# A change to a kernel

A Trainium2 kernel in raw Bass. Each change is traced through the code before it is run; then its result is given, and at the end why.

## The inputs

The reference program's inputs, by name, type and shape:

~~~text
x: float32 [10000, 512]
src: int32 [5000]
dst: int32 [5000]
edge_attr_64: float32 [5000, 64]
L0_gnn_W_e: float32 [64, 512]
L0_gnn_b_e: float32 [512]
L0_gnn_W1: float32 [512, 1024]
L0_gnn_b1: float32 [1024]
L0_gnn_g1: float32 [1024]
L0_gnn_beta1: float32 [1024]
L0_gnn_W2: float32 [1024, 512]
L0_gnn_b2: float32 [512]
L0_gnn_g2: float32 [512]
L0_gnn_beta2: float32 [512]
L0_gnn_eps: float32 []
L0_ffn_controller: float32 [512, 16, 4]
L0_ffn_f1: float32 [512, 16, 4, 32]
L0_ffn_f2: float32 [16, 4, 32, 512]
~~~

## The kernel

This version passes the check below. Parts that the changes do not touch are left out, as marked.

~~~python
import numpy as np
import concourse.bass as bass
from concourse import mybir
from contextlib import ExitStack
F32 = mybir.dt.float32
F32R = mybir.dt.float32r
I32 = mybir.dt.int32
ALU = mybir.AluOpType
ACT = mybir.ActivationFunctionType
AX = mybir.AxisListType
N, H = 10000, 512
E, ED = 5000, 64
P = 128
KH = H // P
# ... lines 15 to 25 stand in the diff
RT = CW // SUB
GT = 16
NE, NS, FF = 16, 4, 32
ES = NE * NS
GB = P // GT
TB = 8
BW = TB * P
NB = -(-N // BW)
F2P = 4
QB = ES // GT
UB = 3
def wait_apart(eng, met, *waits):
    found = [(sem, value if isinstance(value, int) else eng.to_reg(value)) for sem, value in waits]
    eng.wait_ge(*met)
    for sem, value in found:
        eng.wait_ge(sem, value)
def edge_aggregate(nc, sem, psum, ident, x, src, dst, edge_attr, W_e, b_e, agg, W1, w1, vectors, vec):
# ... lines 43 to 121 stand in the diff
                sp.dma_start(web[0:ED, :], W_e).then_inc(wld, 16)
                sp.dma_start(web[ED:ED + 1, :], b_e.rearrange("(a n) -> a n", a=1)).then_inc(wld, 16)
                sp.wait_ge(const, 1)
                for i, (c0, c1) in enumerate(pieces):
# ... lines 126 to 135 stand in the diff
                            for name in ("b1", "g1", "beta1", "b2", "g2", "beta2"):
                                sp.dma_start(vec[name][:, :], vectors[name].rearrange("(m p) -> p m", p=P)).then_inc(vld, 16)
                        sp.dma_start(vec["eps"][:, :], vectors["eps"].rearrange("(a n) -> a n", a=1).to_broadcast([P, 1]))\
# ... lines 139 to 282 stand in the diff
                pe.wait_ge(wld, 32)
                pe.wait_ge(const, CONST)
                embed(0, 0)
                turns(pe, turn)
def split_weight(dve, whole, hi, lo, hi_done, lo_done, k):
    nc_v = dve
    nc_v.tensor_copy(hi[:, k, :], whole[:, k, :]).then_inc(hi_done, 1)
    dve.wait_ge(hi_done, k + 1)
    nc_v.tensor_tensor(lo[:, k, :], whole[:, k, :], hi[:, k, :].bitcast(F32), ALU.subtract).then_inc(lo_done, 1)
def product(nc, out, w_hi, w_lo, a_hi, a_lo, chunks, m, ready=None):
    cols = slice(m * P, (m + 1) * P)
    for k in range(chunks):
        if ready:
            ready(k)
        nc.tensor.matmul(out, w_hi[:, k, cols], a_hi[:, k, :], start=(k == 0), stop=False)
        nc.tensor.matmul(out, w_hi[:, k, cols], a_lo[:, k, :], start=False, stop=False)
        last = nc.tensor.matmul(out, w_lo[:, k, cols], a_hi[:, k, :], start=False, stop=(k == chunks - 1))
    return last
def gnn_up(nc, sem, psum, ident, mhalf, x, agg, w1, vec, h1T, stats1, W2, w2):
    with ExitStack() as ctx:
        def sb(name, shape, dt=F32):
            return ctx.enter_context(nc.sbuf_tensor(name, shape, dt))
        whi, wlo = w1["hi"], w1["lo"]
        b1c, epsc, ope = vec["b1"], vec["eps"], sb("one_plus_eps", [P, 1])
        xt = [sb(f"xt{i}", [P, SUB, H]) for i in range(2)]
        at = [sb(f"at{i}", [P, SUB, H]) for i in range(2)]
        ht = sb("ht", [P, SUB, H])
        st = sb("st", [P, SUB, 6])
        mv = sb("mv", [P, SUB, 2])
        ve, rs, rse = sb("ve", [P, SUB]), sb("rs", [P, SUB]), sb("rse", [P, SUB])
        hhi = [sb(f"hhi{i}", [P, KH, CW], F32R) for i in range(2)]
        hlo = [sb(f"hlo{i}", [P, KH, CW], F32R) for i in range(2)]
        h1o = [sb(f"h1o{i}", [P, KF, CW]) for i in range(2)]
        tb, mb = psum[0:KH], psum[4:8]
        w2ld, w2h, w2l = sem("w2_loaded"), sem("w2_hi_done"), sem("w2_lo_done")
        ldx = [sem(f"x_agg_loaded{i}") for i in range(2)]
        sto = [sem(f"h1_stored{i}") for i in range(2)]
        bst, bag, vpe, rst, rsd = sem("xstats"), sem("xmeanvar"), sem("xvar_eps"), sem("xrstd"), sem("xrstd_eps")
        opr = sem("ope_ready")
        nrm, hrd = sem("x_normalized"), sem("h_ready")
        tpr, hir, lor = sem("h_transposed"), sem("h_hi_ready"), sem("h_lo_ready")
        mmr, evr, str_ = sem("h1_psum"), sem("h1_evicted"), sem("h1_stats")
        def span(c):
            return bass.ds(c * CW, CW)
        def chunks(eng, body):
            body(1, 1)
            body(2, 0)
            with eng.Fori(1, (NCH - 2) // 2) as it:
                body(it * 2 + 1, 1)
                body(it * 2 + 2, 0)
            body(NCH - 1, 1)
        def static(c, least):
            return isinstance(c, int) and c < least
        with nc.Block() as block:
            @block.sync
            def _(sp):
                def load(c, b):
                    if not static(c, 2):
                        sp.wait_ge(hrd, (c - 1) * SUB)
                    rows = x[span(c), :].rearrange("(j p) h -> p j h", p=RT)
                    sp.dma_start(xt[b][0:RT, :, :], rows).then_inc(ldx[b], 16)
                    rows = agg[span(c), :].rearrange("(j p) h -> p j h", p=RT)
                    sp.dma_start(at[b][0:RT, :, :], rows).then_inc(ldx[b], 16)
                def store(c, b):
                    sp.wait_ge(evr, (c + 1) * KF)
                    sp.dma_start(h1T[:, :, span(c)].rearrange("m p n -> p m n"), h1o[b][:, :, :]).then_inc(sto[b], 16)
                load(0, 0)
                load(1, 1)
                sp.dma_start(w2["whole"][:, :, :], W2.rearrange("(k p) n -> p k n", p=P)).then_inc(w2ld, 16)
                load(2, 0)
                store(0, 0)
                with sp.Fori(0, (NCH - 4) // 2) as it:
                    load(it * 2 + 3, 1)
                    store(it * 2 + 1, 1)
                    load(it * 2 + 4, 0)
                    store(it * 2 + 2, 0)
                load(NCH - 1, 1)
# ... lines 360 to 365 left out
            def _(pool):
                def root(c, b):
                    pool.wait_ge(vpe, c + 1)
                    nc.gpsimd.tensor_tensor(rs[0:RT, :], ve[0:RT, :], mhalf[0:RT, 0:SUB], ALU.pow).then_inc(rst, 1)
                root(0, 0)
                def body(c, b):
                    root(c, b)
                    if isinstance(c, int) and c <= 2:
# ... lines 374 to 377 left out
                        for k in half:
                            pool.wait_ge(w2h, k + 1)
                            nc.gpsimd.tensor_tensor(w2["lo"][:, k, :], w2["whole"][:, k, :],
                                                    w2["hi"][:, k, :].bitcast(F32), ALU.subtract).then_inc(w2l, 1)
# ... lines 382 to 384 left out
            def _(dve):
                nc.vector.tensor_scalar_add(ope[:, :], epsc[:, :], 1.0).then_inc(opr, 1)
                dve.wait_ge(opr, 1)
                def prepare(c, b):
                    if b == 0:
                        dve.wait_ge(ldx[0], (c // 2 + 1) * 32 if isinstance(c, int) else (c + 2) * 16)
                    else:
                        dve.wait_ge(ldx[1], (c + 1) * 16)
                    for j in range(SUB):
                        nc.vector.bn_stats(st[0:RT, j, :], xt[b][0:RT, j, :]).then_inc(bst, 1)
                    for j in range(SUB):
                        wait_apart(dve, (opr, 1), (bst, c * SUB + j + 1))
                        nc.vector.bn_aggr(mv[0:RT, j, :], st[0:RT, j, :]).then_inc(bag, 1)
                    dve.wait_ge(bag, c * SUB + SUB)
                    nc.vector.tensor_scalar_add(ve[0:RT, :], mv[0:RT, :, 1], EPS).then_inc(vpe, 1)
                    dve.wait_ge(rst, c + 1)
                    nc.vector.tensor_scalar(rse[0:RT, :], rs[0:RT, :], ope[0:RT, 0:1], None, ALU.mult).then_inc(rsd, 1)
                    dve.wait_ge(rsd, c + 1)
                    if not static(c, 1):
                        dve.wait_ge(tpr, c * KH)
                    for j in range(SUB):
                        nc.vector.tensor_scalar(ht[0:RT, j, :], xt[b][0:RT, j, :], mv[0:RT, j, 0:1], rse[0:RT, j:j + 1],
                                                ALU.subtract, ALU.mult).then_inc(nrm, 1)
                    for j in range(SUB):
                        dve.wait_ge(nrm, c * SUB + j + 1)
                        nc.vector.tensor_tensor(ht[0:RT, j, :], ht[0:RT, j, :], at[b][0:RT, j, :], ALU.add).then_inc(hrd, 1)
                def low(c, b):
                    if not static(c, 2):
                        dve.wait_ge(mmr, (c - 1) * KF)
                    for k in range(KH):
                        dve.wait_ge(hir, c * KH + k + 1)
                        nc.vector.tensor_tensor(hlo[b][:, k, :], tb[k][:, 0:CW], hhi[b][:, k, :].bitcast(F32),
                                                ALU.subtract).then_inc(lor, 1)
                def stats(c, b, m0, m1):
                    for m in range(m0, m1):
                        dve.wait_ge(evr, c * KF + m + 1)
                        nc.vector.bn_stats(stats1[:, m, bass.ds(c * 6, 6)], h1o[b][:, m, :]).then_inc(str_, 1)
# ... lines 422 to 432 left out
            def _(act):
                def high(c, b):
                    if not static(c, 2):
                        act.wait_ge(mmr, (c - 1) * KF)
                    for k in range(KH):
                        act.wait_ge(tpr, c * KH + k + 1)
                        nc.scalar.activation(hhi[b][:, k, :], tb[k][:, 0:CW], ACT.Copy).then_inc(hir, 1)
                def evict(c, b, m0, m1):
                    if not static(c, 2) and m0 == 0:
                        if b == 0:
                            act.wait_ge(sto[0], (c // 2) * 16 if isinstance(c, int) else c * 8)
# ... lines 444 to 446 left out
                    for m in range(m0, m1):
                        act.wait_ge(mmr, c * KF + m + 1)
                        nc.scalar.activation(h1o[b][:, m, :], mb[m % 4][:, 0:CW], ACT.Identity,
                                             bias=b1c[:, m:m + 1]).then_inc(evr, 1)
# ... lines 451 to 458 left out
            def _(pe):
                def turn(c, b):
                    pe.wait_ge(hrd, (c + 1) * SUB)
                    if not static(c, 1):
                        pe.wait_ge(lor, c * KH)
                    for k in range(KH):
                        for j in range(SUB):
                            last = nc.tensor.transpose(tb[k][:, j * RT:(j + 1) * RT], ht[0:RT, j, k * P:(k + 1) * P],
                                                       ident[0:RT, 0:RT])
                        last.then_inc(tpr, 1)
# ... lines 469 to 475 left out
                turn(0, 0)
                def body(c, b):
                    multiply(c - 1, 1 - b, 0, 4)
                    turn(c, b)
# ... lines 480 to 482 left out
def norm_constants(nc, dve, pool_root, gam, bet, stats, mv, ve, rs, sc, sh, sems, n, rows):
    agr, vpe, rst, scr, tmr, shr = sems
    for m in range(n):
        nc.vector.bn_aggr(mv[:, m, :], stats[:, m, :]).then_inc(agr, 1)
    dve.wait_ge(agr, n)
    nc.vector.tensor_scalar_add(ve[:, :], mv[:, :, 1], EPS).then_inc(vpe, 1)
    dve.wait_ge(rst, 1)
    nc.vector.tensor_tensor(sc[:, :], gam[:, :], rs[:, :], ALU.mult).then_inc(scr, 1)
    dve.wait_ge(scr, 1)
    nc.vector.tensor_tensor(rs[:, :], mv[:, :, 0], sc[:, :], ALU.mult).then_inc(tmr, 1)
    dve.wait_ge(tmr, 1)
    nc.vector.tensor_tensor(sh[:, :], bet[:, :], rs[:, :], ALU.subtract).then_inc(shr, 1)
def gnn_down(nc, sem, psum, mhalf, h1T, vec, w2, h2T, stats1, stats2):
    with ExitStack() as ctx:
        def sb(name, shape, dt=F32):
            return ctx.enter_context(nc.sbuf_tensor(name, shape, dt))
        whi, wlo = w2["hi"], w2["lo"]
        b2c, gc, bc = vec["b2"], vec["g1"], vec["beta1"]
        mv, ve, rs = sb("mv1", [P, KF, 2]), sb("ve1", [P, KF]), sb("rs1", [P, KF])
        sc, sh = sb("scale1", [P, KF]), sb("shift1", [P, KF])
        h1 = [sb(f"h1in{i}", [P, KF, CW]) for i in range(2)]
        aw = sb("a_whole", [P, KF, CW])
# ... lines 505 to 514 left out
        def span(c):
            return bass.ds(c * CW, CW)
        def static(c, least):
            return isinstance(c, int) and c < least
        def chunks(eng, body):
            body(0, 0)
            body(1, 1)
            with eng.Fori(1, NCH // 2) as it:
# ... lines 523 to 526 left out
        with nc.Block() as block:
            @block.sync
            def _(sp):
                def load(c, b):
                    if not static(c, 2):
                        sp.wait_ge(hir, (c - 1) * KF)
                    sp.dma_start(h1[b][:, :, :], h1T[:, :, span(c)].rearrange("m p n -> p m n")).then_inc(ldh[b], 16)
                def store(c, b):
                    sp.wait_ge(evr, (c + 1) * KH)
                    sp.dma_start(h2T[:, :, span(c)].rearrange("m p n -> p m n"), h2o[b][:, :, :]).then_inc(sto[b], 16)
                for i in range(PIECES):
                    ks = slice(i * KF // PIECES, (i + 1) * KF // PIECES)
                    sp.dma_start(h1[0][:, ks, :], h1T[ks, :, span(0)].rearrange("m p n -> p m n")).then_inc(ldp[i], 16)
                load(1, 1)
                with sp.Fori(0, NCH // 2 - 1) as it:
                    load(it * 2 + 2, 0)
                    store(it * 2, 0)
                    load(it * 2 + 3, 1)
# ... lines 545 to 550 left out
            def _(pool):
                pool.wait_ge(nrm[1], 1)
                nc.gpsimd.tensor_tensor(rs[:, :], ve[:, :], mhalf[:, 0:KF], ALU.pow).then_inc(nrm[2], 1)
            @block.vector
            def _(dve):
                norm_constants(nc, dve, None, gc, bc, stats1, mv, ve, rs, sc, sh, nrm, KF, None)
                def low(c, b):
                    if not static(c, 2):
                        dve.wait_ge(mmr, (c - 1) * KH)
                    for k in range(KF):
                        dve.wait_ge(hir, c * KF + k + 1)
                        nc.vector.tensor_tensor(alo[b][:, k, :], aw[:, k, :], ahi[b][:, k, :].bitcast(F32),
                                                ALU.subtract).then_inc(lor, 1)
                def stats(c, b):
                    for m in range(KH):
                        dve.wait_ge(evr, c * KH + m + 1)
                        nc.vector.bn_stats(stats2[:, m, bass.ds(c * 6, 6)], h2o[b][:, m, :]).then_inc(str_, 1)
# ... lines 568 to 578 left out
            def _(act):
                act.wait_ge(nrm[5], 1)
                def nonlinear(c, b):
# ... lines 582 to 585 left out
                    for k in range(KF):
# ... lines 587 to 590 left out
                        nc.scalar.activation(aw[:, k, :], h1[b][:, k, :], ACT.Silu, bias=sh[:, k:k + 1],
                                             scale=sc[:, k:k + 1]).then_inc(awr, 1)
                        act.wait_ge(awr, c * KF + k + 1)
                        nc.scalar.activation(ahi[b][:, k, :], aw[:, k, :], ACT.Copy).then_inc(hir, 1)
                def evict(c, b):
# ... lines 596 to 598 left out
                    for m in range(KH):
                        act.wait_ge(mmr, c * KH + m + 1)
                        nc.scalar.activation(h2o[b][:, m, :], psum[(4 * b + m)][:, 0:CW], ACT.Identity,
                                             bias=b2c[:, m:m + 1]).then_inc(evr, 1)
# ... lines 603 to 612 left out
            def _(pe):
                def multiply(c, b):
                    if not static(c, 1):
                        pe.wait_ge(lor, (c + 1) * KF)
                    for m in range(KH):
# ... lines 618 to 620 left out
                        product(nc, psum[4 * b + m][:, 0:CW], whi, wlo, ahi[b], alo[b], KF, m, part).then_inc(mmr, 1)
                chunks(pe, multiply)
def mixture(nc, sem, psum, ident, mhalf, x, h2T, x1d, vec, controller, f1, f2, out, stats2):
    with ExitStack() as ctx:
        def sb(name, shape, dt=F32):
            return ctx.enter_context(nc.sbuf_tensor(name, shape, dt))
        f1s = sb("f1s", [P, KH, ES * FF])
        f2s = sb("f2s", [P, NE, H])
# ... lines 629 to 638 left out
        x1 = [sb(f"x1_{i}", [P, H]) for i in range(2)]
        st, mv = sb("st2", [P, 6]), sb("mvx", [P, 2])
        ve, rs = sb("vex", [P, 1]), sb("rsx", [P, 1])
        xn = sb("xn2", [P, H])
        xhi = [sb(f"xn2_hi{i}", [P, H], F32R) for i in range(2)]
        xlo = [sb(f"xn2_lo{i}", [P, H], F32R) for i in range(2)]
# ... lines 645 to 649 left out
        ihi = [sb(f"inter_hi{i}", [P, H], F32R) for i in range(UB)]
        ilo = [sb(f"inter_lo{i}", [P, H], F32R) for i in range(UB)]
        x1b = [sb(f"x1_back{i}", [P, H]) for i in range(2)]
        rep = sb("rep", [ES, QB * P], F32R)
        repf = x1b[0][0:ES, :]
        pidx, pq = sb("pidx", [P, 1], I32), sb("pq", [P, 2], I32)
# ... lines 656 to 658 left out
        bA, bB, bD, bF = psum[0], psum[1], psum[3:5], psum[7]
        bI = [psum[2], psum[5], psum[6]]
# ... lines 661 to 670 left out
        bst, bag, vpe, rst = sem("x1_stats"), sem("x1_meanvar"), sem("x1_var_eps"), sem("x1_rstd")
        xnr, xhr, xlr, t2, xTr = sem("xn2_ready"), sem("xn2_hi_r"), sem("xn2_lo_r"), sem("xn2_transposed"), sem("xn2T_ready")
# ... lines 673 to 678 left out
        def static(c, least):
            return isinstance(c, int) and c < least
        def row(k, j):
            if isinstance(k, int) and k * TB + j >= (NB - 1) * TB:
                return N - BW + (k - (NB - 1)) * BW + j * P
# ... lines 684 to 686 left out
        def blocks(eng, body):
            body(0, None)
            body(1, 0)
            with eng.Fori(2, NB - 2) as k:
# ... lines 691 to 696 left out
        def exists(k, j):
            return k is not None and not (isinstance(k, int) and k == NB - 1 and j >= TB)
        def schedule(front, back):
            if front is not None and static(front, 1):
# ... lines 701 to 703 left out
            for m in range(STEPS):
                goal = min(QB * (m + 1) - 2, UNITS)
                units = list(range(given, goal)) if back is not None else []
# ... lines 707 to 752 left out
        with nc.Block() as block:
            @block.sync
            def _(sp):
# ... lines 756 to 817 left out
            def _(pool):
# ... lines 819 to 828 left out
                nc.gpsimd.affine_select(out=repf[:, :], in_=repf[:, :], compare_op=ALU.is_ge, fill=0.0, base=0,
                                        pattern=[[1, QB * P]], channel_multiplier=-GB).then_inc(cst, 1)
                pool.wait_ge(cst, 5)
                nc.gpsimd.affine_select(out=repf[:, :], in_=repf[:, :], compare_op=ALU.is_ge, fill=0.0, base=GB - 1,
                                        pattern=[[-1, QB * P]], channel_multiplier=GB).then_inc(cst, 1)
                def keep(k, j):
                    t = k * TB + j
                    free = [] if static(k, 1) else [(rp, t - TB + 1)]
                    wait_apart(pool, (cst, 6), (pnr, t + 1), *free)
                    nc.gpsimd.tensor_copy(pT[:, j, :], pn[j % 2][:, :].bitcast(F32)).then_inc(pTr, 1)
                def body(k, kb):
                    for what, n in schedule(k, kb):
                        if what == "turn_g":
# ... lines 842 to 844 left out
                            free = [] if static(t, 2) else [(yp, (t - 1) * KH)]
# ... lines 846 to 854 left out
            def _(dve):
# ... lines 856 to 880 left out
                def normalize(k, j):
                    t = k * TB + j
                    dve.wait_ge(rst, t + 1)
                    if not static(t, 1):
                        dve.wait_ge(t2, t)
                        dve.wait_ge(xlr, t)
                    nc.vector.tensor_scalar(xn[:, :], x1[j % 2][:, :], mv[:, 0:1], rs[:, 0:1],
                                            ALU.subtract, ALU.mult).then_inc(xnr, 1)
# ... lines 889 to 954 left out
            def _(act):
                act.wait_ge(nrm[5], 1)
                def nonlinear(k, p, chunks):
# ... lines 958 to 962 left out
                    for c in chunks:
                        nc.scalar.activation(gT[:, c, :], h2[p % 2][:, c, :], ACT.Silu, bias=sh[:, c:c + 1],
                                             scale=sc[:, c:c + 1]).then_inc(gr, 1)
# ... lines 966 to 1010 left out
            def _(pe):
                def turn_g(k, kb, j, rowed):
# ... lines 1013 to 1018 left out
                    for c in range(KH):
                        last = nc.tensor.transpose(bA[:, c * P:(c + 1) * P],
                                                   gT[:, c, (j % 2) * P:(j % 2 + 1) * P], ident[:, :])
                    last.then_inc(t1, 1)
                def turn_x(k, j):
# ... lines 1024 to 1027 left out
                    for c in range(KH):
                        last = nc.tensor.transpose(bB[:, c * P:(c + 1) * P], xn[:, c * P:(c + 1) * P], ident[:, :])
                    last.then_inc(t2, 1)
                def logits(k, j):
# ... lines 1032 to 1038 left out
                    for c in range(KH):
                        last = nc.tensor.matmul(bL, cts[:, c, :], xT[:, c, :], start=(c == 0), stop=(c == KH - 1))
# ... lines 1041 to 1062 left out
                def rows(k, kb, j, turned):
# ... lines 1064 to 1068 left out
                    for b in range(QB):
                        last = nc.tensor.matmul(bA[:, b * P:(b + 1) * P], rep[:, b * P:(b + 1) * P], pT[:, j, :],
                                                start=True, stop=True)
                    last.then_inc(rp, 1)
                def inter(kb, u):
# ... lines 1074 to 1081 left out
                    for i in range(NS):
                        e = 4 * b + i
                        last = nc.tensor.matmul(bI[u % UB][32 * i:32 * i + 32, :],
# ... lines 1085 to 1097 left out
                def inner(k, h):
# ... lines 1099 to 1102 left out
                    for e in range(8 * h, 8 * h + 8):
                        for c in range(KH):
                            for s in range(NS):
                                es = e * NS + s
                                last = nc.tensor.matmul(
# ... lines 1108 to 1140 left out
def gnn_mixture(nc, x, src, dst, edge_attr, W_e, b_e, W1, b1, g1, beta1, W2, b2, g2, beta2, eps,
                controller, f1, f2, out):
    agg = nc.dram_tensor("aggregate", [N + TRASH, H], F32, kind="Internal").ap()
# ... lines 1144 to 1146 left out
    with ExitStack() as ctx:
        psum = [ctx.enter_context(nc.psum_tensor(f"bank{i}", [P, 512], F32)) for i in range(8)]
        ident = ctx.enter_context(nc.sbuf_tensor("ident", [P, P], F32))
        mhalf = ctx.enter_context(nc.sbuf_tensor("mhalf", [P, KF], F32))
        stats2 = ctx.enter_context(nc.sbuf_tensor("stats2", [P, KH, NCH * 6], F32))
        def sem(name):
            return ctx.enter_context(nc.semaphore(name))
# ... lines 1154 to 1170 left out
        with nc.sbuf_tensor("stats1", [P, KF, NCH * 6], F32) as stats1, ExitStack() as second:
            def split_buffers(ctx, name, chunks, width):
                return {part: ctx.enter_context(nc.sbuf_tensor(f"{name}_{part}", [P, chunks, width], F32R))
# ... lines 1174 to 1202 left out
~~~

## The check

Each version is built for the chip and then run in the instruction-level simulator with its race detector on. The run must end, and the outputs must be finite and agree with the reference within bounds. A version can fail by a data race, a semaphore race, a deadlock, NaN or inf, wrong values, a read of memory that it has not written, or a refusal by the build. The simulator fills memory that was never written with NaN and refuses most reads of bytes that still belong to an earlier tile.

## Change 1, to the kernel above

~~~diff
--- before.py
+++ after.py
@@ -15,11 +15,12 @@
 F = 2 * H
 KF = F // P
 EPS = 1e-5
-ET = E // P
-ER = E - ET * P
-EU = 8
+PAIRS = -(-E // (2 * P))
+ER = E - (PAIRS * 2 - 1) * P
+PU = 4
+ROOTS = 2
 ZQ = 3
-TRASH = P
+TRASH = 2 * P
 CW = 500
 NCH = N // CW
 SUB = 4
@@ -43,79 +44,75 @@
     with ExitStack() as ctx:
         def sb(name, shape, dt=F32):
             return ctx.enter_context(nc.sbuf_tensor(name, shape, dt))
+        def buffers(name, shape, dt=F32, n=PU):
+            return [sb(f"{name}{i}", shape, dt) for i in range(n)]
         zeros = sb("zeros", [P, 2048])
         web = sb("web", [ED + 1, H])
-        before = sb("before", [P, P])
-        trash = sb("trash", [P, 1])
-        mhalf = sb("mhalf_e", [P, 1])
-        eaT = sb("eaT", [ED + 1, EU, P])
-        dcol = [sb(f"dcol{i}", [P, 1], I32) for i in range(EU)]
-        scol = [sb(f"scol{i}", [P, 1], I32) for i in range(EU)]
-        drow = [sb(f"drow{i}", [P, P], I32) for i in range(EU)]
-        ea = [sb(f"ea{i}", [P, ED]) for i in range(EU)]
-        xg = [sb(f"xg{i}", [P, H]) for i in range(EU)]
-        dcolf = [sb(f"dcolf{i}", [P, 1]) for i in range(EU)]
-        sel = [sb(f"sel{i}", [P, P]) for i in range(EU)]
-        scr = sb("scr", [P, P])
-        cnt = [sb(f"cnt{i}", [P, 1]) for i in range(EU)]
-        away = [sb(f"away{i}", [P, 1]) for i in range(EU)]
-        idx = [sb(f"idx{i}", [P, 1], I32) for i in range(EU)]
-        st = [sb(f"est{i}", [P, 6]) for i in range(EU)]
-        mv = [sb(f"emv{i}", [P, 2]) for i in range(EU)]
-        ve = [sb(f"eve{i}", [P, 1]) for i in range(EU)]
-        rs = [sb(f"ers{i}", [P, 1]) for i in range(EU)]
-        xn = [sb(f"exn{i}", [P, H]) for i in range(EU)]
-        pre = [sb(f"pre{i}", [P, H]) for i in range(EU)]
-        msg = [sb(f"msg{i}", [P, H]) for i in range(EU)]
-        comb = [sb(f"comb{i}", [P, H]) for i in range(EU)]
-        tp, emb, cps = psum[0:2], psum[2:5], psum[5:8]
+        before = sb("before", [P, 2, 2 * P])
+        trash = sb("trash", [P, 2])
+        mhalf = sb("mhalf_e", [P, 2])
+        eaT = sb("eaT", [ED + 1, PU, 2 * P])
+        dcol, scol = buffers("dcol", [P, 2], I32, PU + 1), buffers("scol", [P, 2], I32, PU + 1)
+        drow, ea = buffers("drow", [P, 2 * P], I32, PU + 1), buffers("ea", [P, 2, ED], F32, PU + 1)
+        xg = buffers("xg", [P, 2, H])
+        dcolf, cnt, away = buffers("dcolf", [P, 2]), buffers("cnt", [P, 2]), buffers("away", [P, 2])
+        sel, scr = buffers("sel", [P, 2, 2 * P]), sb("scr", [P, 2, 2 * P])
+        idx = buffers("idx", [P, 2], I32)
+        st, mv = buffers("est", [P, 2, 6]), buffers("emv", [P, 2, 2])
+        ve, rs, nb = buffers("eve", [P, 2]), buffers("ers", [P, 2]), buffers("enb", [P, 2])
+        xn, pre = buffers("exn", [P, 2, H]), buffers("pre", [P, 2, H])
+        msg, comb = buffers("msg", [P, 2, H]), buffers("comb", [P, 2, H])
+        tp, emb, cps = psum[0:2], psum[2:6], psum[6:8]
         wld, const = sem("edge_w_loaded"), sem("edge_const")
         zeroed = [sem(f"zeroed{i}") for i in range(ZQ)]
         vld = sem("vectors_loaded")
         w1ld, w1h, w1l = sem("w1_loaded"), sem("w1_hi_done"), sem("w1_lo_done")
-        ld = [sem(f"edge_loaded{i}") for i in range(EU)]
-        gat = [sem(f"rows_gathered{i}") for i in range(EU)]
+        ld = [sem(f"edge_loaded{i}") for i in range(PU + 1)]
+        gat = [sem(f"rows_gathered{i}") for i in range(PU)]
         sca = sem("rows_added")
         dcf, sl, ct, aw, ix = sem("dstf"), sem("sel_ready"), sem("cnt_ready"), sem("away_ready"), sem("idx_ready")
-        bst, bag, vpe, rst = sem("estats"), sem("emeanvar"), sem("evar_eps"), sem("erstd")
+        bst, bag, vpe, rst, nbr = sem("estats"), sem("emeanvar"), sem("evar_eps"), sem("erstd"), sem("emean_rstd")
         xnr, prr, msr = sem("exn_ready"), sem("pre_ready"), sem("msg_ready")
         tpr, etr, emr, cpr, cbr = sem("ea_transposed"), sem("eaT_ready"), sem("emb_ready"), sem("comb_psum"), sem("comb_ready")
-        CONST = 6
-        TURNS = ET // EU + 1
+        CONST = 10
+        LOADS = 7 * 16
         flat = agg.rearrange("a b -> (a b)").rearrange("(p c) -> p c", p=P)
         cols = flat.shape[1]
         pieces = [(c, min(c + 2048, cols)) for c in range(0, cols, 2048)]
-        ROOTS = EU - 2
-        def tile_of(it, u):
-            it, u = it + u // EU, u % EU
-            rows = ER if isinstance(it, int) and it * EU + u == ET else P
-            return it * EU + u, u, rows, it
+        TURNS = PAIRS // PU
+        def pair_of(it, u):
+            it, u = it + u // PU, u % PU
+            return it * PU + u, u, it
+        def inputs(g, u):
+            return PU if isinstance(g, int) and g == PAIRS - 1 else u
+        def loaded(g, u, it):
+            return (ld[PU], LOADS) if inputs(g, u) == PU else (ld[u], (it + 1) * LOADS)
         def turns(eng, turn):
-            turn(0, False)
+            turn(0)
             with eng.Fori(1, TURNS - 2) as it:
-                turn(it, False)
-            turn(TURNS - 2, False)
-            turn(TURNS - 1, True)
+                turn(it)
+            turn(TURNS - 2)
+            turn(TURNS - 1)
         def exists(it, u):
-            return not isinstance(it, int) or it * EU + u <= ET
-        def used(t, u, n):
-            earlier = [v for v in range(EU) if v % n == u % n]
-            back = n if u >= n else EU - max(earlier) + u
-            return 0 if isinstance(t, int) and t < back else t - back + 1
+            return not isinstance(it, int) or it * PU + u < PAIRS
+        def from_(g, least):
+            return not isinstance(g, int) or g >= least
         def all_zero(eng):
             for i in range(ZQ):
                 eng.wait_ge(zeroed[i], 16 * len(pieces[i::ZQ]))
-        def static0(value):
-            return isinstance(value, int) and value == 0
         def load(eng, it, u):
-            t, u, p, it = tile_of(it, u)
-            if not (isinstance(it, int) and it == 0):
-                wait_apart(eng, (const, CONST), (ix, t - EU + 1), (gat[u], it * 16), (tpr, t - EU + 1))
-            e0 = t * P
-            eng.dma_start(scol[u][0:p, :], src[bass.ds(e0, p)].rearrange("(p a) -> p a", a=1)).then_inc(ld[u], 16)
-            eng.dma_start(dcol[u][0:p, :], dst[bass.ds(e0, p)].rearrange("(p a) -> p a", a=1)).then_inc(ld[u], 16)
-            eng.dma_start(drow[u][0:p, 0:p], dst[bass.ds(e0, p)].rearrange("(a p) -> a p", a=1).to_broadcast([p, p])).then_inc(ld[u], 16)
-            eng.dma_start(ea[u][0:p, :], edge_attr[bass.ds(e0, p), :]).then_inc(ld[u], 16)
+            g, u, it = pair_of(it, u)
+            i, e0 = inputs(g, u), g * 2 * P
+            if i == u and from_(g, PU):
+                wait_apart(eng, (const, CONST), (ix, 2 * (g - PU + 1)), (gat[u], it * 32), (tpr, g - PU + 1))
+            rows = (P, P) if i == u else (P, ER)
+            for j, p in enumerate(rows):
+                span = bass.ds(e0 + j * P, p)
+                eng.dma_start(scol[i][0:p, j:j + 1], src[span].rearrange("(p a) -> p a", a=1)).then_inc(ld[i], 16)
+                eng.dma_start(dcol[i][0:p, j:j + 1], dst[span].rearrange("(p a) -> p a", a=1)).then_inc(ld[i], 16)
+                eng.dma_start(ea[i][0:p, j, :], edge_attr[span, :]).then_inc(ld[i], 16)
+            eng.dma_start(drow[i][:, 0:sum(rows)], dst[bass.ds(e0, sum(rows))].rearrange("(a p) -> a p", a=1)
+                          .to_broadcast([P, sum(rows)])).then_inc(ld[i], 16)
         with nc.Block() as block:
             @block.sync
             def _(sp):
@@ -126,10 +123,12 @@
                     if i >= ZQ:
                         sp.wait_ge(zeroed[i % ZQ], 16 * (i // ZQ))
                     sp.dma_start(flat[:, c0:c1], zeros[:, 0:c1 - c0]).then_inc(zeroed[i % ZQ], 16)
-                def turn(it, last):
-                    for u in range(EU):
-                        if exists(it, u + EU):
-                            load(sp, it, u + EU)
+                sp.wait_ge(const, CONST)
+                load(sp, TURNS - 1, PU - 1)
+                def turn(it):
+                    for u in range(PU):
+                        if exists(it, u + PU + 1):
+                            load(sp, it, u + PU)
                     if isinstance(it, int) and it == 0:
                         sp.dma_start(w1["whole"][:, :, :], W1.rearrange("(k p) n -> p k n", p=P)).then_inc(w1ld, 16)
                         with nc.allow_non_contiguous_dma(reason="vectors by channel"):
@@ -139,144 +138,190 @@
                             .then_inc(vld, 16)
                 turns(sp, turn)
                 sp.wait_ge(vld, 16 * len(vec))
-                sp.wait_ge(sca, 16 * (ET + 1))
+                sp.wait_ge(sca, 32 * PAIRS)
                 all_zero(sp)
             @block.scalar
             def _(act):
                 def attributes(it, u):
-                    t, u, p, it = tile_of(it, u)
-                    act.wait_ge(tpr, t + 1)
-                    if not (isinstance(it, int) and it == 0):
-                        act.wait_ge(emr, t - EU + 1)
-                    nc.scalar.activation(eaT[0:ED, u, 0:p], tp[u % 2][0:ED, 0:p], ACT.Copy).then_inc(etr, 1)
-                def turn(it, last):
-                    for u in range(EU):
-                        t, _, p, _ = tile_of(it, u)
+                    g, u, it = pair_of(it, u)
+                    act.wait_ge(tpr, g + 1)
+                    if from_(g, PU):
+                        act.wait_ge(emr, 2 * (g - PU + 1))
+                    nc.scalar.activation(eaT[0:ED, u, :], tp[u % 2][0:ED, 0:2 * P], ACT.Copy).then_inc(etr, 1)
+                def normalize(it, u):
+                    g, u, it = pair_of(it, u)
+                    act.wait_ge(nbr, g + 1)
+                    if from_(g, PU):
+                        act.wait_ge(prr, 2 * (g - PU + 1))
+                    for j in range(2):
+                        nc.scalar.activation(xn[u][:, j, :], xg[u][:, j, :], ACT.Identity, bias=nb[u][:, j:j + 1],
+                                             scale=rs[u][:, j:j + 1]).then_inc(xnr, 1)
+                def turn(it):
+                    for u in range(PU):
+                        g, _, _ = pair_of(it, u)
                         if exists(it, u + 1):
                             attributes(it, u + 1)
-                        act.wait_ge(prr, t + 1)
-                        if not (isinstance(it, int) and it == 0):
-                            act.wait_ge(cpr, t - EU + 1)
-                        nc.scalar.activation(msg[u][0:p, :], pre[u][0:p, :], ACT.Relu).then_inc(msr, 1)
-                        act.wait_ge(cpr, t + 1)
-                        if not (isinstance(it, int) and it == 0):
-                            act.wait_ge(sca, (t - EU + 1) * 16)
-                        nc.scalar.activation(comb[u][0:p, :], cps[u % 3][0:p, :], ACT.Copy).then_inc(cbr, 1)
-                for u in range(EU):
+                        for j in range(2):
+                            act.wait_ge(prr, 2 * g + j + 1)
+                            if from_(g, PU) and j == 0:
+                                act.wait_ge(cpr, 2 * (g - PU + 1))
+                            nc.scalar.activation(msg[u][:, j, :], pre[u][:, j, :], ACT.Relu).then_inc(msr, 1)
+                        if exists(it, u + 1):
+                            normalize(it, u + 1)
+                        for j in range(2):
+                            act.wait_ge(cpr, 2 * g + j + 1)
+                            if from_(g, PU) and j == 0:
+                                act.wait_ge(sca, (g - PU + 1) * 32)
+                            nc.scalar.activation(comb[u][:, j, :], cps[j][:, :], ACT.Copy).then_inc(cbr, 1)
+                for u in range(PU):
                     load(act, 0, u)
                 act.wait_ge(const, CONST)
                 attributes(0, 0)
+                normalize(0, 0)
                 turns(act, turn)
             @block.gpsimd
             def _(pool):
                 nc.gpsimd.memset(zeros[:, :], 0.0).then_inc(const, 1)
-                nc.gpsimd.memset(before[:, :], 1.0).then_inc(const, 1)
+                nc.gpsimd.memset(before[:, :, :], 1.0).then_inc(const, 1)
                 pool.wait_ge(const, 2)
-                nc.gpsimd.affine_select(out=before[:, :], in_=before[:, :], compare_op=ALU.is_gt, fill=0.0,
-                                        base=0, pattern=[[-1, P]], channel_multiplier=1).then_inc(const, 1)
-                nc.gpsimd.iota(trash[:, :], pattern=[[0, 1]], base=N, channel_multiplier=1,
+                nc.gpsimd.affine_select(out=before[:, :, :], in_=before[:, :, :], compare_op=ALU.is_gt, fill=0.0,
+                                        base=0, pattern=[[P, 2], [-1, 2 * P]], channel_multiplier=1).then_inc(const, 1)
+                nc.gpsimd.iota(trash[:, :], pattern=[[P, 2]], base=N, channel_multiplier=1,
                                allow_small_or_imprecise_dtypes=True).then_inc(const, 1)
-                pool.wait_ge(const, 4)
+                nc.gpsimd.iota(dcol[PU][:, :], pattern=[[P, 2]], base=N, channel_multiplier=1).then_inc(const, 1)
+                nc.gpsimd.iota(drow[PU][:, :], pattern=[[1, 2 * P]], base=N, channel_multiplier=0).then_inc(const, 1)
+                nc.gpsimd.memset(scol[PU][:, :], 0).then_inc(const, 1)
+                nc.gpsimd.memset(ea[PU][:, :, :], 0.0).then_inc(const, 1)
+                pool.wait_ge(const, 8)
                 nc.gpsimd.memset(mhalf[:, :], -0.5).then_inc(const, 1)
-                pool.wait_ge(const, 5)
+                pool.wait_ge(const, 9)
                 nc.gpsimd.memset(eaT[ED:ED + 1, :, :], 1.0).then_inc(const, 1)
                 pool.wait_ge(const, CONST)
                 def gather(it, u):
-                    t, u, p, it = tile_of(it, u)
-                    free = [] if isinstance(it, int) and it == 0 else [(xnr, t - EU + 1)]
-                    wait_apart(pool, (const, CONST), (ld[u], (it + 1) * 64), *free)
-                    nc.gpsimd.indirect_dma_start(
-                        out=xg[u][0:p, :], out_offset=None, in_=x,
-                        in_offset=bass.IndirectOffsetOnAxis(ap=scol[u][0:p, 0:1], axis=0)).then_inc(gat[u], 16)
+                    g, u, it = pair_of(it, u)
+                    free = [(xnr, 2 * (g - PU + 1))] if from_(g, PU) else []
+                    wait_apart(pool, (const, CONST), loaded(g, u, it), *free)
+                    for j in range(2):
+                        nc.gpsimd.indirect_dma_start(
+                            out=xg[u][:, j, :], out_offset=None, in_=x, in_offset=bass.IndirectOffsetOnAxis(
+                                ap=scol[inputs(g, u)][:, j:j + 1], axis=0)).then_inc(gat[u], 16)
                 def root(it, u):
-                    t, u, p, it = tile_of(it, u)
-                    pool.wait_ge(vpe, t + 1)
-                    nc.gpsimd.tensor_tensor(rs[u][0:p, :], ve[u][0:p, :], mhalf[0:p, :], ALU.pow).then_inc(rst, 1)
+                    g, u, it = pair_of(it, u)
+                    pool.wait_ge(vpe, g + 1)
+                    nc.gpsimd.tensor_tensor(rs[u][:, :], ve[u][:, :], mhalf[:, :], ALU.pow).then_inc(rst, 1)
                 def scatter(it, u):
-                    t, u, p, it = tile_of(it, u)
-                    earlier = [] if isinstance(t, int) and t == 0 else [(sca, t * 16)]
-                    wait_apart(pool, (const, CONST), (cbr, t + 1), *earlier)
-                    nc.gpsimd.indirect_dma_start(
-                        out=agg, out_offset=bass.IndirectOffsetOnAxis(ap=idx[u][0:p, 0:1], axis=0),
-                        in_=comb[u][0:p, :], in_offset=None, compute_op=ALU.add).then_inc(sca, 16)
-                for u in range(EU):
+                    g, u, it = pair_of(it, u)
+                    earlier = [(sca, g * 32)] if from_(g, 1) else []
+                    wait_apart(pool, (const, CONST), (cbr, 2 * (g + 1)), *earlier)
+                    for j in range(2):
+                        nc.gpsimd.indirect_dma_start(
+                            out=agg, out_offset=bass.IndirectOffsetOnAxis(ap=idx[u][:, j:j + 1], axis=0),
+                            in_=comb[u][:, j, :], in_offset=None, compute_op=ALU.add).then_inc(sca, 16)
+                for u in range(PU):
                     gather(0, u)
-                    if u >= 2:
-                        root(0, u - 2)
+                    if 1 <= u <= ROOTS:
+                        root(0, u - 1)
                 all_zero(pool)
-                def turn(it, last):
-                    for u in range(EU):
+                def turn(it):
+                    for u in range(PU):
                         scatter(it, u)
-                        if exists(it, u + EU):
-                            gather(it, u + EU)
+                        if exists(it, u + PU):
+                            gather(it, u + PU)
                         if exists(it, u + ROOTS):
                             root(it, u + ROOTS)
                 turns(pool, turn)
             @block.vector
             def _(dve):
                 dve.wait_ge(const, CONST)
-                def tile(it, u):
-                    t, u, p, it = tile_of(it, u)
-                    first = isinstance(it, int) and it == 0
-                    dve.wait_ge(ld[u], (it + 1) * 64)
-                    if not first:
-                        dve.wait_ge(sca, (t - EU + 1) * 16)
-                        dve.wait_ge(cpr, t - EU + 1)
-                    nc.vector.tensor_copy(dcolf[u][0:p, :], dcol[u][0:p, :]).then_inc(dcf, 1)
-                    dve.wait_ge(dcf, t + 1)
-                    nc.vector.tensor_scalar(sel[u][0:p, 0:p], drow[u][0:p, 0:p], dcolf[u][0:p, 0:1], None,
-                                            ALU.is_equal).then_inc(sl, 1)
-                    wait_apart(dve, (const, CONST), (sl, t + 1))
-                    nc.vector.tensor_tensor_reduce(out=scr[0:p, 0:p], in0=sel[u][0:p, 0:p], in1=before[0:p, 0:p],
-                                                   scale=1.0, scalar=0.0, op0=ALU.mult, op1=ALU.max,
-                                                   accum_out=cnt[u][0:p, 0:1]).then_inc(ct, 1)
-                    nc.vector.tensor_tensor(away[u][0:p, :], trash[0:p, :], dcolf[u][0:p, :], ALU.subtract).then_inc(aw, 1)
-                    dve.wait_ge(ct, t + 1)
-                    dve.wait_ge(aw, t + 1)
-                    nc.vector.scalar_tensor_tensor(out=idx[u][0:p, :], in0=away[u][0:p, :], scalar=cnt[u][0:p, 0:1],
-                                                   in1=dcolf[u][0:p, :], op0=ALU.mult, op1=ALU.add).then_inc(ix, 1)
-                    dve.wait_ge(gat[u], (it + 1) * 16)
-                    nc.vector.bn_stats(st[u][0:p, :], xg[u][0:p, :]).then_inc(bst, 1)
-                    wait_apart(dve, (const, CONST), (bst, t + 1))
-                    nc.vector.bn_aggr(mv[u][0:p, :], st[u][0:p, :]).then_inc(bag, 1)
-                    dve.wait_ge(bag, t + 1)
-                    nc.vector.tensor_scalar_add(ve[u][0:p, :], mv[u][0:p, 1:2], EPS).then_inc(vpe, 1)
-                    dve.wait_ge(rst, t + 1)
-                    nc.vector.tensor_scalar(xn[u][0:p, :], xg[u][0:p, :], mv[u][0:p, 0:1], rs[u][0:p, 0:1],
-                                            ALU.subtract, ALU.mult).then_inc(xnr, 1)
-                    dve.wait_ge(xnr, t + 1)
-                    dve.wait_ge(emr, t + 1)
-                    if not first:
-                        dve.wait_ge(msr, t - EU + 1)
-                    nc.vector.tensor_tensor(pre[u][0:p, :], xn[u][0:p, :], emb[u % 3][0:p, :], ALU.add).then_inc(prr, 1)
-                def turn(it, last):
-                    for u in range(EU):
-                        tile(it, u)
+                def front(it, u):
+                    g, u, it = pair_of(it, u)
+                    i = inputs(g, u)
+                    dve.wait_ge(*loaded(g, u, it))
+                    if from_(g, PU):
+                        dve.wait_ge(sca, (g - PU + 1) * 32)
+                        dve.wait_ge(cpr, 2 * (g - PU + 1))
+                    nc.vector.tensor_copy(dcolf[u][:, :], dcol[i][:, :]).then_inc(dcf, 1)
+                    dve.wait_ge(dcf, g + 1)
+                    for j in range(2):
+                        nc.vector.tensor_scalar(sel[u][:, j, :], drow[i][:, :], dcolf[u][:, j:j + 1], None,
+                                                ALU.is_equal).then_inc(sl, 1)
+                    nc.vector.tensor_tensor(away[u][:, :], trash[:, :], dcolf[u][:, :], ALU.subtract).then_inc(aw, 1)
+                    for j in range(2):
+                        wait_apart(dve, (const, CONST), (sl, 2 * g + j + 1))
+                        nc.vector.tensor_tensor_reduce(out=scr[:, j, :], in0=sel[u][:, j, :], in1=before[:, j, :],
+                                                       scale=1.0, scalar=0.0, op0=ALU.mult, op1=ALU.max,
+                                                       accum_out=cnt[u][:, j:j + 1]).then_inc(ct, 1)
+                    dve.wait_ge(gat[u], (it + 1) * 32)
+                    for j in range(2):
+                        nc.vector.bn_stats(st[u][:, j, :], xg[u][:, j, :]).then_inc(bst, 1)
+                    dve.wait_ge(aw, g + 1)
+                    for j in range(2):
+                        dve.wait_ge(ct, 2 * g + j + 1)
+                        nc.vector.scalar_tensor_tensor(out=idx[u][:, j:j + 1], in0=away[u][:, j:j + 1],
+                                                       scalar=cnt[u][:, j:j + 1], in1=dcolf[u][:, j:j + 1],
+                                                       op0=ALU.mult, op1=ALU.add).then_inc(ix, 1)
+                    for j in range(2):
+                        wait_apart(dve, (const, CONST), (bst, 2 * g + j + 1))
+                        nc.vector.bn_aggr(mv[u][:, j, :], st[u][:, j, :]).then_inc(bag, 1)
+                    dve.wait_ge(bag, 2 * (g + 1))
+                    nc.vector.tensor_scalar_add(ve[u][:, :], mv[u][:, :, 1], EPS).then_inc(vpe, 1)
+                def shift(it, u):
+                    g, u, it = pair_of(it, u)
+                    dve.wait_ge(rst, g + 1)
+                    nc.vector.scalar_tensor_tensor(out=nb[u][:, :], in0=mv[u][:, :, 0], scalar=-1.0, in1=rs[u][:, :],
+                                                   op0=ALU.mult, op1=ALU.mult).then_inc(nbr, 1)
+                def add(it, u):
+                    g, u, it = pair_of(it, u)
+                    for j in range(2):
+                        dve.wait_ge(xnr, 2 * g + j + 1)
+                        dve.wait_ge(emr, 2 * g + j + 1)
+                        if from_(g, PU) and j == 0:
+                            dve.wait_ge(msr, 2 * (g - PU + 1))
+                        nc.vector.tensor_tensor(pre[u][:, j, :], xn[u][:, j, :], emb[2 * (u % 2) + j][:, :],
+                                                ALU.add).then_inc(prr, 1)
+                def turn(it):
+                    for u in range(PU):
+                        if exists(it, u + 1):
+                            front(it, u + 1)
+                        add(it, u)
+                        if exists(it, u + 1):
+                            shift(it, u + 1)
                     if isinstance(it, int) and it == TURNS - 2:
                         dve.wait_ge(w1ld, 16)
                         for k in range(KH):
                             split_weight(nc.vector, w1["whole"], w1["hi"], w1["lo"], w1h, w1l, k)
+                front(0, 0)
+                shift(0, 0)
                 turns(dve, turn)
                 dve.wait_ge(w1l, KH)
             @block.tensor
             def _(pe):
                 def embed(it, u):
-                    t, u, p, it = tile_of(it, u)
-                    waits = [(etr, used(t, u, 2))]
-                    wait_apart(pe, (const, CONST), (ld[u], (it + 1) * 64), *(w for w in waits if not static0(w[1])))
-                    nc.tensor.transpose(tp[u % 2][0:ED, 0:p], ea[u][0:p, :], ident[0:p, 0:p]).then_inc(tpr, 1)
-                    pe.wait_ge(etr, t + 1)
-                    if not static0(used(t, u, 3)):
-                        pe.wait_ge(prr, used(t, u, 3))
-                    nc.tensor.matmul(emb[u % 3][0:p, :], eaT[:, u, 0:p], web[:, :], start=True, stop=True).then_inc(emr, 1)
+                    g, u, it = pair_of(it, u)
+                    free = [(etr, g - 1)] if from_(g, 2) else []
+                    wait_apart(pe, (const, CONST), loaded(g, u, it), *free)
+                    for j in range(2):
+                        last = nc.tensor.transpose(tp[u % 2][0:ED, j * P:(j + 1) * P], ea[inputs(g, u)][:, j, :],
+                                                   ident[:, :])
+                    last.then_inc(tpr, 1)
+                    pe.wait_ge(etr, g + 1)
+                    if from_(g, 2):
+                        pe.wait_ge(prr, 2 * (g - 1))
+                    for j in range(2):
+                        nc.tensor.matmul(emb[2 * (u % 2) + j][:, :], eaT[:, u, j * P:(j + 1) * P], web[:, :],
+                                         start=True, stop=True).then_inc(emr, 1)
                 def combine(it, u):
-                    t, u, p, it = tile_of(it, u)
-                    pe.wait_ge(msr, t + 1)
-                    if not static0(used(t, u, 3)):
-                        pe.wait_ge(cbr, used(t, u, 3))
-                    nc.tensor.matmul(cps[u % 3][0:p, :], sel[u][0:p, 0:p], msg[u][0:p, :], start=True, stop=True).then_inc(cpr, 1)
-                def turn(it, last):
-                    for u in range(EU):
+                    g, u, it = pair_of(it, u)
+                    pe.wait_ge(msr, 2 * (g + 1))
+                    for j in range(2):
+                        if from_(g, 1):
+                            pe.wait_ge(cbr, 2 * (g - 1) + j + 1)
+                        for i in range(2):
+                            last = nc.tensor.matmul(cps[j][:, :], sel[u][:, i, j * P:(j + 1) * P], msg[u][:, i, :],
+                                                    start=(i == 0), stop=(i == 1))
+                        last.then_inc(cpr, 1)
+                def turn(it):
+                    for u in range(PU):
                         if exists(it, u + 1):
                             embed(it, u + 1)
                         combine(it, u)
~~~

### Trace

1. The hunks in order.
 - Constants: `PAIRS`=20, `ER`=5000-39*128=8, `PU`=4, `ROOTS`=2, `TRASH`=256.
 - Buffers: tiles become pairs `[P, 2, ...]`, inputs get a fifth set, `nb` is new, and PSUM splits into `tp` 0-1, `emb` 2-5, `cps` 6-7.
 - Semaphores: `ld` 5, `gat` 4, `nbr` new, `CONST`=10, `LOADS`=112.
 - Helpers: `pair_of`, `inputs`, `loaded`, `from_` replace `tile_of` and `used`.
 - SP: loads pair 19 first, then g+4; final wait `32 * PAIRS`.
 - ACT: takes over the normalization and copies `comb` per half.
 - Pool: six instructions on constants between `wait_ge(const, 2)` and `wait_ge(const, 8)`; two gathers and two scatters per pair.
 - DVE: `front`, `shift`, `add`.
 - PE: two transposes and two embeds per pair, and accumulation over `i` in `combine`.

2. Trip counts. `Fori(1, TURNS - 2)` is Fori(1,3). In `gnn_up`, Fori(1,9) must end at chunk 18 before `body(19)`, so the end is exclusive, giving it=1,2. Turns 0,1,2,3,4 cover 20 pairs. A register `it` reaches at most 2+1=3 after carry, hence g at most 15; pair 19 is always met with an integer, so `inputs` selects set 4 correctly.

3. Does every pair get loaded once? ACT loads 0-3. SP loads g+4 when `exists(it, u + PU + 1)`: turns 0-2 load 4-15, and turn 3 has 12+u+5<20, so u=0,1,2 load 16-18. Pair 19 comes from `load(sp, TURNS - 1, PU - 1)`. Each load is 2*3+1=7 DMAs, matching 112. Its `ld[PU]` reaches 112 once; set u waits (it+1)*112.

4. Are the partial rows of pair 19 written? Rows are (128, 8), from 4864 to 5000. Pool fills `dcol[PU]` with N+p+128j, `drow[PU]` with N+q, `scol[PU]` with 0 and `ea[PU]` with 0. SP waits `const` 10 before overwriting the real part, so the fill is ordered first. Padding row p of j=1 has dst N+128+p, and `drow` at q=128+p holds the same number. It matches only itself, so its count is 0 and its index is its own trash row. Real duplicates go to N+p+128j, a different row each. Maximum 10255 is inside N+256 rows.

5. The enlarged `agg`: 10256*512/128=41024 columns is 21 pieces, the last of 64 columns. `all_zero` counts `len(pieces[i::ZQ])`, which follows the number of pieces.

6. Constant semaphores. Pool waits 2, issues affine_select, three iotas and two memsets (3 to 8), then waits 8; 9 and 10 are separated. No reader waits for a value between 2 and 8. The affine value is 128j+p-q>0, so `before[p,j,q]` marks q earlier than row j*128+p.

7. Input reuse. For g=4, the load waits `ix`>=2, `gat[0]`>=32 and `tpr`>=1. `idx` follows the waits on `ct`, `sl` and `dcf`, so `dcol` and `drow` of pair 0 are read; both gathers and the transposes are done. For g=13 (it=3,u=1) the values are 20, 96, 10: pair 9 and three earlier visits. Closed.

8. DVE chain inside `front`. `dcf`>=g+1 precedes `sel`; `sl`>=2g+j+1 precedes the reduce; `aw` and `ct` precede `idx`; `bst` precedes `bn_aggr`; `bag`>=2(g+1) precedes `ve`. Reads after writes on DVE all have the semaphore that the Trainium skill's Vector engine page calls necessary. `scr[:, j]` is written again only after the previous pair's `ct` was waited for.

9. Reuse of moved buffers. `rs[u]` is now read by ACT in normalize(g-4). Could `root(g)` overwrite it? It waits `vpe`>=g+1, from front(g), which DVE issues after add(g-2), and that waited `xnr` for pair g-2. ACT issues normalizations in order, so the old read is over. `nb[u]` is covered likewise: shift(g) follows add(g-1). `xg[u]` waits `xnr` 2(g-3), and `bn_stats` preceded through `nbr`. `xn` waits `prr`, `pre` waits `msr`, `msg` waits `cpr`, `comb` and `idx` wait `sca` (g-3)*32, `sel` waits `cpr`.

10. PSUM. `tp[u % 2]` for g waits `etr`>=g-1, which is pair g-2; PU is even, so parity of u equals parity of g across turns. `emb[2 * (u % 2) + j]` waits `prr`>=2(g-1), both adds of g-2. `cps[j]` waits `cbr`>=2(g-1)+j+1, the copy of that half for g-1. PE and a reader therefore never share a bank. The two matmuls in `combine` use start at i=0 only, and the group in the other bank starts after; no `first_mm` clears a live sum. Each output is 512 fp32, one bank.

11. Deadlock, by hand. Pool: gather 0, gather 1, root 0, gather 2, root 1, gather 3, zero wait, then scatter(g), gather(g+4), root(g+2). DVE: front 0, shift 0, then front(g+1), add(g), shift(g+1). Root 1 needs front 1, which needs gather 1 and, through shift 0 ahead of it, root 0, both issued earlier on Pool. Shift(2) needs root 2 after scatter 0, which needs add(0), already issued. ACT normalize(g+1) needs scatter(g-1), whose copies ACT issued a turn before. Front(g+1) needs scatter(g-3) and gather(g+1), earlier still. PE embed(g+1) needs add(g-1). At the end, pairs 16-19 have no further loads and root(19) occurs at g=17. No cycle.

12. Values. `out[q]` sums over both halves i of `sel[p,i,q]*msg[p,i]`, so the first occurrence in a pair gets the full sum and later ones go to trash. `nb`=-mean*rstd with scale `rs` gives the same normalization, and the Trainium skill's ScalarE page allows per-partition bias and scale pointers.

13. The two scatters of a pair run with nothing between them, both accumulating into `agg`. Can they meet in a row? The Trainium skill's DMA page warns that an accumulate beside another access of the same bytes loses an addition. Step 4 makes all 256 indices of a pair distinct, across j too, so the bytes differ. The next pair waits `sca`>=32g, which needs both completions in full. A detector judging by the whole tensor would object; the printed lines show no shared row.

14. Space. Large growth: `drow` 1024, `ea` 512, `sel` 4096, `scr` 1536, `before` 1536 bytes, about 8.5 KiB per partition, bringing the edge tiles to about 114 KiB. `w1` adds some 48 KiB. Whether `w2` is also held then lies in the left-out lines, so the total cannot be formed.

15. Operands. Pool touches SBUF only; `add` has one PSUM input; column slices `[:, j:j + 1]` keep the partition in dim 0. The memset of `eaT` at partition 64 covers the whole new width, and ACT writes only rows 0-63.

16. Weighing: no certain fault was met. The riskiest new access is the pair of unordered accumulating scatters, closed by `before[:, j, :]` over 256 columns together with `trash` at N+p+128j. Hidden space is the second risk. The forecast is a pass.

Verdict before the run: it passes the check (chance of passing: 77 in 100).

### Result

The version passed the check.

## Why change 1 passed

A near version failed with a data race:

~~~text
RaceCondition: Single-core race (core 0)
WRITE(scr) without proper synchronization with prior op WRITE(scr) which is DVE instruction #5, but this WRITE is only synchronized with DVE instructions through #3.
Prior Instruction I-1128 : DVE TENSOR_TENSOR_REDUCE_MULT_MAX wait:S[sel_ready]>=1 out=[dt.float32@scr_set:[[256, 128], [1, 256]], dt.float32@cnt0_set:[[2, 128], [1, 1]]] in=[dt.float32@sel0_set:[[512, 128], [1, 256]], dt.float32@before_set:[[512, 128], [1, 256]], 0, 1] isa_opcode=174 verify=True op_name=TENSOR_TENSOR_REDUCE_MULT_MAX rd1_en=True subdim=0 shape=CustomDveShape.TTSS imm2=0.0 row=1 perf_max=0 stateful=False 
[cut]
~~~

From that version to this one:

~~~diff
--- before.py
+++ after.py
@@ -57,5 +57,5 @@
         xg = buffers("xg", [P, 2, H])
         dcolf, cnt, away = buffers("dcolf", [P, 2]), buffers("cnt", [P, 2]), buffers("away", [P, 2])
-        sel, scr = buffers("sel", [P, 2, 2 * P]), sb("scr", [P, 2 * P])
+        sel, scr = buffers("sel", [P, 2, 2 * P]), sb("scr", [P, 2, 2 * P])
         idx = buffers("idx", [P, 2], I32)
         st, mv = buffers("est", [P, 2, 6]), buffers("emv", [P, 2, 2])
@@ -128,5 +128,5 @@
                 def turn(it):
                     for u in range(PU):
-                        if exists(it, u + PU + 1 if isinstance(it, int) and it == TURNS - 2 else u + PU):
+                        if exists(it, u + PU + 1):
                             load(sp, it, u + PU)
                     if isinstance(it, int) and it == 0:
@@ -249,5 +249,5 @@
                     for j in range(2):
                         wait_apart(dve, (const, CONST), (sl, 2 * g + j + 1))
-                        nc.vector.tensor_tensor_reduce(out=scr[:, :], in0=sel[u][:, j, :], in1=before[:, j, :],
+                        nc.vector.tensor_tensor_reduce(out=scr[:, j, :], in0=sel[u][:, j, :], in1=before[:, j, :],
                                                        scale=1.0, scalar=0.0, op0=ALU.mult, op1=ALU.max,
                                                        accum_out=cnt[u][:, j:j + 1]).then_inc(ct, 1)
~~~

The easiest place to break was `scr`, the discarded product of the two duplicate counts. In `front` both reduces are issued before any `dve.wait_ge(ct, ...)`; the second waits only for `(const, CONST)` and `(sl, 2 * g + j + 1)`.

`out=scr[:, j, :]`, over a tile of `[P, 2, 2 * P]`, gives each reduce its own 256 columns. Between pairs, `dve.wait_ge(ct, 2 * g + j + 1)` for both halves precedes the next `front`.

The near version wrote `scr[:, :]` twice. In the first pair the DVE order is copy, two `sel`, `away`, reduce, reduce. The wait `sl`>=2 covers instruction #3, the second `sel`; the first reduce is #5. The message says exactly that: the prior write is #5, synchronization reaches only #3.

The rule behind the message: on DVE, a second write to the same bytes needs a wait that covers the first, or an explicit drain, even though both are on one engine. The old kernel had one reduce per tile and waited `ct` at `t + 1` before the next tile.

`scr` is never read in the printed lines, so harm on a chip from the near version looks unlikely; not run.

The trace in hindsight. The forecast was right. 

Step 8 decided the place where the near version failed, but closed only the reuse of `scr` between pairs, by `ct`. That the two reduces inside one pair write different halves was left implicit in its `scr[:, j]`. Step 16 therefore ranked the scatters above the closer risk.

The pass settles step 13's doubt about the detector and the scatters, and step 14's open space total, which rested on left-out lines. Recounted: 21 pieces with 64 columns last, 20, 96 and 10 for pair 13, and 8704 bytes of growth all hold.

To carry over. When a loop body is split into several instructions issued before their completion wait, check that each discarded output, such as the full product of a reduce, has its own slice or a wait on the previous write.
